# A change to a kernel

A Trainium2 kernel in raw Bass. Each change is traced through the code before it is run; then its result is given, and at the end why.

## The inputs

From the reference program:

~~~python
kernel_name = 'mk_sandwich_d1_jaxref_r4_19b08c'
~~~

The reference program's inputs, by name, type and shape:

~~~text
L0_attn_x: float32 [1, 2048, 512]
L0_attn_Wq: float32 [512, 512]
L0_attn_Wk: float32 [512, 512]
L0_attn_Wv: float32 [512, 512]
L0_attn_Wo: float32 [512, 512]
L0_attn_Wbeta: float32 [512, 16]
L0_attn_ln_w: float32 [16, 32]
L0_attn_ln_b: float32 [16, 32]
L0_attn_Wg1: float32 [512, 32]
L0_attn_Wg2: float32 [32, 512]
L0_attn_norm_w: float32 [512]
L0_ffn_gate_w: float32 [512, 1536]
L0_ffn_up_w: float32 [512, 1536]
L0_ffn_down_w: float32 [1536, 512]
L0_ffn_gate_scale: float32 [1536]
L0_ffn_up_scale: float32 [1536]
L0_ffn_down_scale: float32 [512]
~~~

## The kernel

This version passes the check below. Parts that the changes do not touch are left out, as marked.

~~~python
from contextlib import ExitStack
import numpy as np
import concourse.bass as bass
from concourse import mybir
F32 = mybir.dt.float32
F32R = mybir.dt.float32r
I32 = mybir.dt.int32
ALU = mybir.AluOpType
ACT = mybir.ActivationFunctionType
AX_X = mybir.AxisListType.X
P = 128
T, D = 2048, 512
H, DH = 16, 32
CH = 16
DG = 32
I = 1536
NT = T // P
NC = P // CH
KD = D // P
MI = I // P
RM = 2
NR = MI // RM
PAIR = 2 * P
# ... lines 24 to 29 stand in the diff
C_CHM = C_TRI + 64
C_ROW = C_CHM + 64
# ... lines 32 to 39 stand in the diff
        self.sem, self.names, self.next = sem, names.split(), 0
    def one(self, name):
        assert self.names[self.next] == name, (name, self.names[self.next])
        self.next = (self.next + 1) % len(self.names)
        return self.sem, 1
    def at(self, name, n):
        return len(self.names) * n + self.names.index(name) + 1
def begun(n):
    return not isinstance(n, int) or n >= 0
def build(nc, x, wq, wk, wv, wo, wbeta, wg1, wg2, norm_w, ln_w, ln_b, gate_w, up_w, down_w,
          gate_s, up_s, down_s, ln_wf, ln_bf, consts, out):
    ctx = ExitStack()
    with ctx:
        def sb(name, cols, dt=F32, rows=P):
            return ctx.enter_context(nc.sbuf_tensor(name, [rows, cols], dt))
        def sem(name):
            return ctx.enter_context(nc.semaphore(name))
# ... lines 57 to 60 left out
        nw, gs, us = sb("nw", KD), sb("gs", MI), sb("us", MI)
        ds = sb("ds", D)
        bR = sb("bR", 64)
        wF, bF, wbF = sb("wF", 4), sb("bF", 4), sb("wbF", 4)
        wK, w2K = sb("wK", 64), sb("w2K", 64)
        cst = sb("cst", NCONST)
        ident = cst[:, C_ID:C_ID + P]
        xt, xnT = sb("xt", D), sb("xnT", D)
        xn = dv = rT = sb("xn_dv_rT", D)
        qtok = kn = thT = sb("q_kn_th", D)
# ... lines 71 to 100 stand in the diff
        st["y"] = sb("st_y", 6)
        mv = {n: sb(f"mv_{n}", 2) for n in "pafy"}
        ve = {n: sb(f"ve_{n}", 1) for n in "pafy"}
# ... lines 104 to 106 left out
        kss, rk = sb("kss", H), sb("rk", H)
        qss, rq = sb("qss", H), sb("rq", H)
        oss, ro = sb("oss", H), sb("ro", H)
        pause = sb("pause", 1)
# ... lines 111 to 119 stand in the diff
        s_wk, s_wv, s_wq, s_wo = sem("s_wk"), sem("s_wv"), sem("s_wq"), sem("s_wo")
        s_stage = [sem(f"s_stage{n}") for n in range(len(wst))]
        s_magic, s_shift, s_quant = sem("s_magic"), sem("s_shift"), sem("s_quant")
        s_mask = sem("s_mask")
        s_zero = sem("s_zero")
        s_setup = sem("s_setup")
        s_x, s_out = sem("s_x"), sem("s_out")
        s_xr = [sem(f"s_xr{s}") for s in range(2)]
# ... lines 128 to 147 stand in the diff
        tail_g = Steps(sem("tail_g"), "ra nba rf nbf")
        pair_t = Steps(sem("pair_t"), "xT0 xT1")
        pair_a = Steps(sem("pair_a"), "xh x1h")
        pair_v = Steps(sem("pair_v"), "xl")
        ffn_t = Steps(sem("ffn_t"), "g u")
# ... lines 153 to 159 stand in the diff
        x_t = x.rearrange("(t p) d -> t p d", p=P)
        out_t = out.rearrange("(t p) d -> t p d", p=P)
        def rows(t):
            return t[:, :].rearrange("p (m e) -> p m e", e=DH)
        def heads(t):
            return t[:, :].rearrange("p (h e) -> p h e", e=DH)
        def wide(t, n=DH):
            return t.unsqueeze(2).broadcast_to([t.shape[0], t.shape[1], n])
        def feat(t):
            return t[:, :].rearrange("p (lo m c) -> p m lo c", lo=2, c=CH)
        def bdk(s):
            return BDk[s][:, :].rearrange("p (m gp r) -> p m gp r", gp=2, r=64)
# ... lines 172 to 178 stand in the diff
            for t in range(FILL):
# ... lines 180 to 189 left out
        def rounds(t, s, h):
# ... lines 191 to 199 stand in the diff
        UNITS = 3 * MI
        def units(t, j):
            c = NC * t + j if isinstance(t, int) else -1
            return [u for u in range(c * 3 // 2, (c + 1) * 3 // 2) if u < UNITS] if c >= 0 else []
        def last_units(t, j):
            return units(t, j - 1) if j else units(t - 1, NC - 1) if isinstance(t, int) and t else []
        block = ctx.enter_context(nc.Block())
        @block.sync
        def _(sp):
            def stage(u):
                src = (gate_w, up_w, down_w)[u % 3]
# ... lines 211 to 231 left out
            def body(t, s, h):
                norm, prep, scan, post, tail = live(t)
# ... lines 234 to 252 left out
        def _(pe):
            mm = nc.tensor.matmul
# ... lines 255 to 258 left out
            def turn(dst, src, one):
                for g in range(4):
                    ins = nc.tensor.transpose(dst[:, g * P:(g + 1) * P], src[:, g * P:(g + 1) * P], ident)
                ins.then_inc(*one)
# ... lines 263 to 274 left out
                    pe.wait_ge(prep_v.sem, prep_v.at("em", t - 1))
# ... lines 276 to 294 left out
                pe.wait_ge(prep_a.sem, prep_a.at("qT", t))
                turn(PA[1], qtok, prep_t.one("qT2"))
            def prep_vv(t):
                pe.wait_ge(prep_v.sem, prep_v.at("qR", t))
# ... lines 299 to 307 left out
                pe.wait_ge(prep_v.sem, prep_v.at("kR", t))
# ... lines 309 to 311 left out
            def prep_cen(t):
                pe.wait_ge(prep_a.sem, prep_a.at("rT", t))
                mm(PA[0][:, :], cst[:, C_CEN:C_CEN + P], rT[:, :], start=True, stop=True).then_inc(*prep_t.one("cen"))
            def prep_brow(t):
                pe.wait_ge(prep_v.sem, prep_v.at("rR", t))
                mm(PA[0][:, 0:P], cst[:, C_REP:C_REP + P], bx[:, :], start=True, stop=True).then_inc(*prep_t.one("brow"))
            def read_state(n, j, s):
# ... lines 319 to 322 left out
                if begun(c - 1):
# ... lines 324 to 330 stand in the diff
                    pe.wait_ge(diag_a.sem, diag_a.at(f"q{j // 4}", n))
                if begun(c - 1):
                    pe.wait_ge(scan_a.sem, scan_a.at("qh", c - 1))
                for gh in range(2):
                    for gp in range(2):
# ... lines 336 to 353 stand in the diff
                pe.wait_ge(post_v.sem, post_v.at("ogT", n))
# ... lines 355 to 403 left out
            def body(t, s, h):
                norm, prep, scan, post, tail = live(t)
                o = 1 - s
                ffn = rounds(t, s, h)
                for j in range(NC):
# ... lines 409 to 438 left out
                            ffn_u(*ffn[2])
# ... lines 440 to 446 stand in the diff
                        if s and is_pair(h - 1):
                            pair_xT(h - 1)
                    if j == 3 and prep:
# ... lines 450 to 482 left out
        def _(act):
            fn = nc.scalar.activation
# ... lines 485 to 494 left out
                    act.wait_ge(prep_v.sem, prep_v.at("thR", t - 1))
# ... lines 496 to 502 left out
                    act.wait_ge(prep_v.sem, prep_v.at("bx", t - 1))
# ... lines 504 to 507 left out
                    act.wait_ge(prep_v.sem, prep_v.at("rR", t - 1))
# ... lines 509 to 514 left out
            def prep_BDk(t, s):
                act.wait_ge(prep_t.sem, prep_t.at("kT1", t))
                if begun(NC * (t - 1) - 1):
                    act.wait_ge(scan_t.sem, scan_t.at("kh", NC * (t - 1) - 1))
                for h in range(4):
                    q = slice(32 * h, 32 * h + 32)
# ... lines 521 to 526 stand in the diff
                    ins = fn(rT[:, m * P:(m + 1) * P], PA[0][:, m * P:(m + 1) * P], ACT.Identity,
                             scale=wF[:, m:m + 1], bias=wbF[:, m:m + 1])
                ins.then_inc(*prep_a.one("rT"))
            def prep_th(t):
                act.wait_ge(prep_t.sem, prep_t.at("gate", t))
                fn(thT[:, :], PA[1][:, :], ACT.Tanh, scale=0.5).then_inc(*prep_a.one("th"))
            def diag_q(n, half, s):
                act.wait_ge(prep_a.sem, prep_a.at("qT", n))
                if begun(NC * (n - 1) + 4 * half + 3):
                    act.wait_ge(scan_t.sem, scan_t.at("qs", NC * (n - 1) + 4 * half + 3))
                for h in range(4):
                    q = slice(32 * h, 32 * h + 32)
                    ins = fn(bdq[q, half, :, :, own(h)],
                             qT[s][q, :].rearrange("p (g f j c) -> p f g j c", g=4, f=2, j=4)[:, half], ACT.Copy)
                ins.then_inc(*diag_a.one(f"q{half}"))
# ... lines 542 to 548 stand in the diff
                act.wait_ge(scan_t.sem, scan_t.at("qa", NC * n + j))
                if j == 0:
                    if begun(n - 2):
                        act.wait_ge(post_v.sem, post_v.at("n", n - 2))
                fn(chunk_cols(qhR[s], j), QH[:, 0:64].rearrange("p (gh e) -> p gh e", gh=2), ACT.Copy)\
                    .then_inc(*scan_a.one("qh"))
            def post_qsq(n, s):
                act.wait_ge(scan_a.sem, scan_a.at("qh", NC * n + NC - 1))
# ... lines 557 to 560 left out
                act.wait_ge(post_v.sem, post_v.at("og", n))
# ... lines 562 to 591 left out
            def pair_x1h(p):
# ... lines 593 to 595 left out
                for k in range(2):
                    ins = fn(x1h[k][:, :], x1[k][:, :], ACT.Copy)
                ins.then_inc(*pair_a.one("x1h"))
# ... lines 599 to 607 stand in the diff
                ins.then_inc(*ffn_a.one("silu"))
            def ffn_fh(p, r):
                c = NR * p + r
# ... lines 611 to 614 left out
            def body(t, s, h):
                norm, prep, scan, post, tail = live(t)
# ... lines 617 to 619 left out
                for j in range(NC):
                    if scan and (prep or j + 1 < NC):
                        act.wait_ge(scan_t.sem, scan_t.at("kh", NC * t + j))
                        if j + 1 < NC:
                            chunk_q(t, j + 1, s)
# ... lines 625 to 630 stand in the diff
# ... lines 631 to 635 left out
                    if j == 1:
                        if tail:
                            tail_xf(t - 2, s, h - 1)
                        if prep:
                            prep_q(t + 1)
# ... lines 641 to 646 stand in the diff
                            prep_ksq(t + 1)
                    if j == 3:
                        if prep:
# ... lines 650 to 652 left out
# ... lines 653 to 658 stand in the diff
                            post_osq(t - 1)
                        if prep:
                            diag_q(t + 1, 0, o)
                    if j == 5:
                        if prep:
                            prep_BDk(t + 1, o)
                        if 2 in ffn:
# ... lines 666 to 671 stand in the diff
# ... lines 672 to 684 left out
            def prologue():
# ... lines 686 to 692 left out
# ... lines 693 to 698 stand in the diff
# ... lines 699 to 701 left out
# ... lines 702 to 776 stand in the diff
# ... lines 777 to 779 left out
            def fin_ry(n):
                pool.wait_ge(fin_v.sem, fin_v.at("yve", n))
# ... lines 782 to 818 stand in the diff
                        if fin:
                            fin_ry(2 * (h - 2) + 1)
                        if norm:
# ... lines 822 to 832 stand in the diff
                pool.wait_ge(s_const, 16)
                norm_rs(0)
# ... lines 835 to 842 stand in the diff
            tt, ts, stt = nc.vector.tensor_tensor, nc.vector.tensor_scalar, nc.vector.scalar_tensor_tensor
            red = nc.vector.tensor_reduce
            def add_eps(dst, src, eps, one):
                ts(dst, src, eps, None, ALU.add).then_inc(*one)
            def norm_stats(src, k, steps, names, n):
                a, b, c, d = names
                nc.vector.bn_stats(st[k][:, :], src).then_inc(*steps.one(a))
                dve.wait_ge(steps.sem, steps.at(a, n))
                nc.vector.memset(pause[:, :], 0.0)
                nc.vector.bn_aggr(mv[k][:, :], st[k][:, :]).then_inc(*steps.one(b))
                dve.wait_ge(steps.sem, steps.at(b, n))
                ts(nm[k][:, :], mv[k][:, 0:1], -1.0, None, ALU.mult).then_inc(*steps.one(c))
# ... lines 855 to 858 left out
# ... lines 859 to 866 stand in the diff
                    dve.wait_ge(prep_t.sem, prep_t.at("brow", t - 1))
                for gh in range(2):
                    e = bt[:, :].rearrange("p (gp gh h) -> p gh gp h", gp=2, gh=2)[:, gh]
# ... lines 870 to 872 left out
                ins.then_inc(*prep_v.one("bx"))
            def turn(dst, src, one):
# ... lines 875 to 882 stand in the diff
                dve.wait_ge(prep_t.sem, prep_t.at("qT2", t))
                tt(heads(kn), heads(PA[0]), wide(rk[:, :]), ALU.mult).then_inc(*prep_v.one("kn"))
            def prep_d(t):
                dve.wait_ge(prep_v.sem, prep_v.at("kn", t))
                dve.wait_ge(prep_t.sem, prep_t.at("v", t))
# ... lines 888 to 897 stand in the diff
            def prep_eta(t, s):
                dve.wait_ge(prep_t.sem, prep_t.at("brow", t))
                tt(em.rearrange("p (m h) -> p m h", h=8), PA[0][:, 0:P].rearrange("p (m h) -> p m h", h=8),
                   cst[:, C_ROW:C_ROW + 8].unsqueeze(1).broadcast_to([P, 16, 8]), ALU.mult).then_inc(*prep_v.one("em"))
                dve.wait_ge(prep_v.sem, prep_v.at("em", t))
                red(etaR[:, s * 16:(s + 1) * 16], em.rearrange("p (m h) -> p m h", h=8), AX_X, ALU.add)\
                    .then_inc(*prep_v.one("er"))
                dve.wait_ge(prep_v.sem, prep_v.at("er", t))
                tt(etaM[:, s * 32:(s + 1) * 32].rearrange("p (m gp) -> p m gp", gp=2),
                   wide(etaR[:, s * 16:(s + 1) * 16], 2),
                   cst[:, C_GPM:C_GPM + 2].unsqueeze(1).broadcast_to([P, 16, 2]), ALU.mult).then_inc(*prep_v.one("eM"))
            def g2(t, w=DH):
                return t.rearrange("p (gh e) -> p gh e", e=w)
# ... lines 911 to 953 stand in the diff
                tt(S, S, dS.rearrange("p (g e) -> p g e", e=DH), ALU.add).then_inc(*scan_v.one("S"))
# ... lines 955 to 974 stand in the diff
            def post_ogT(n):
                dve.wait_ge(post_v.sem, post_v.at("on", n))
                nc.vector.transpose(feat(ogT), rows(o2)).then_inc(*post_v.one("ogT"))
# ... lines 978 to 1001 left out
            def ffn_fl(p, r):
                dve.wait_ge(ffn_a.sem, ffn_a.at("fh", NR * p + r))
                tt(fl[:, :], f[:, :], fh[:, :].bitcast(F32), ALU.subtract).then_inc(*low_v.one("fl"))
# ... lines 1005 to 1016 left out
            def magic(u):
# ... lines 1018 to 1020 left out
                m = wmg[u % 2]
                ts(m[:, :].bitcast(I32), wst[u % 3][:, :].bitcast(I32), 0x7F800000, 0x00400000,
# ... lines 1023 to 1028 stand in the diff
                    .then_inc(s_quant, 1)
            def body(t, s, h):
                norm, prep, scan, post, tail = live(t)
# ... lines 1032 to 1034 left out
                for j in range(NC):
                    if scan:
                        scan_front(t, j, s)
                        scan_back(t, j, s)
                    if j == 0 and post:
# ... lines 1040 to 1045 stand in the diff
                        ffn_f(*ffn[1])
                    if j == 4 and prep:
# ... lines 1048 to 1060 left out
                    if j == 0:
                        if tail:
                            tail_x1(t - 2, s)
                        if 0 in ffn:
# ... lines 1065 to 1070 stand in the diff
                        if fin:
                            fin_stats(2 * (h - 2))
                        if prep:
                            prep_kss(t + 1)
                    if j == 3:
                        if prep:
                            prep_qR(t + 1, o)
                        if fin:
# ... lines 1079 to 1084 stand in the diff
                            prep_d(t + 1)
                        if post:
# ... lines 1087 to 1091 left out
                            x_stats(t + 2)
# ... lines 1093 to 1098 stand in the diff
                            fin_out(2 * (h - 2) + 1, 1)
                    if j == 7:
                        if prep:
                            prep_eta(t + 1, o)
# ... lines 1103 to 1119 stand in the diff
                prep_qR(0, 0)
                prep_kn(0)
# ... lines 1122 to 1127 stand in the diff
                dve.wait_ge(s_wo, 16)
# ... lines 1129 to 1131 left out
                ins.then_inc(s_setup, 1)
                dve.wait_ge(s_setup, 4)
                dve.wait_ge(s_mask, 2)
            timeline(body, prologue, dve)
def _consts():
    tok = np.arange(P)
    c, gp, h4 = tok % CH, tok // 64, tok // CH % 4
    table = np.zeros((P, NCONST), np.float32)
# ... lines 1140 to 1144 left out
    table[:, C_ROW:C_ROW + 8] = (gp[:, None] == col[None, :] // 4) & (h4[:, None] == col[None, :] % 4)
# ... lines 1146 to 1153 stand in the diff
    a = a.reshape(2, 2, 4, DH).transpose(0, 2, 1, 3)[:, :, None]
    return np.broadcast_to(a, (2, 4, CH, 2, DH)).reshape(P, 2 * DH)
# ... lines 1156 to 1168 left out
    ins = {
        "x": A["L0_attn_x"].reshape(T, D), "wq": columns(A["L0_attn_Wq"]),
        "wk": columns(A["L0_attn_Wk"]), "wv": columns(A["L0_attn_Wv"]),
        "wo": _by_feature(A["L0_attn_Wo"]).reshape(D, D), "wbeta": A["L0_attn_Wbeta"], "wg1": A["L0_attn_Wg1"], "wg2": columns(A["L0_attn_Wg2"]),
        "norm_w": _by_feature(A["L0_attn_norm_w"]).T, "ln_w": _by_row(A["L0_attn_ln_w"]),
        "ln_b": _by_row(A["L0_attn_ln_b"]), "gate_w": blocks(A["L0_ffn_gate_w"], I),
# ... lines 1175 to 1189 left out
~~~

## The check

Each version is built for the chip and then run in the instruction-level simulator with its race detector on. The run must end, and the outputs must be finite and agree with the reference within bounds. A version can fail by a data race, a semaphore race, a deadlock, NaN or inf, wrong values, a read of memory that it has not written, or a refusal by the build. The simulator fills memory that was never written with NaN and refuses most reads of bytes that still belong to an earlier tile. The race detector takes semaphore waits and drains, with what follows from them, as order. Queue order serves between TensorE's matmuls and transposes, except in the row-tile case below; on another engine it does not order a compute instruction's write after an earlier compute instruction's read, whatever the distance. It also counts as data races, when nothing orders them, two engines on one PSUM bank and 32-partition quadrant, reads included; two matmuls from different row tiles of one tiling mode into one bank and quadrant; and two Pool instructions in which different Q7 cores both read or both write the same 16 partitions, the cores being counted from each operand's start partition. A wait on an engine's compute instruction covers its earlier compute instructions. Most reads of SBUF or PSUM bytes last written under another tensor's name are refused, padding included.

## Change 1, to the kernel above

~~~diff
--- before.py
+++ after.py
@@ -24,6 +24,7 @@
 KAPPA = float(DH) ** 0.5
 EPS_LN = 1e-5
 EPS = 1e-6
+PAD = (DH * EPS / 2) ** 0.5
 C_ID = 0
 C_REP = C_ID + P
 C_TRI = C_REP + P
@@ -32,8 +33,9 @@
 C_GPM = C_ROW + 8
 C_HM = C_GPM + 2
 C_NH = C_HM + 4
-C_ONE = C_NH + 16
-C_CEN = C_ONE + 16
+C_ONE = C_NH + 1
+C_EPS = C_ONE + 1
+C_CEN = C_EPS + 3
 NCONST = C_CEN + P
 class Steps:
     def __init__(self, sem, names):
@@ -71,30 +73,30 @@
         g1T = sb("g1T", P, rows=DG)
         bt, bx = sb("bt", H), sb("bx", P)
         etaR, etaM = sb("etaR", 2 * 16), sb("etaM", 2 * 32)
-        qT, qR, rR, kR, thR = ([sb(f"{n}{s}", D) for s in range(2)] for n in ("qT", "qR", "rR", "kR", "thR"))
+        qT, qR, thR = ([sb(f"{n}{s}", D) for s in range(2)] for n in ("qT", "qR", "thR"))
+        rR, kR = sb("rR", D), sb("kR", D)
         BDk = [sb(f"BDk{s}", 2 * NC * 2 * 64) for s in range(2)]
         BDq = sb("BDq", 2 * NC * 2 * 64)
-        BDkR, ATB = sb("BDkR", 2 * P), sb("ATB", P)
+        BDkR = sb("BDkR", NC * P)
+        ATB = sb("ATB", P)
         SQ = sb("SQ", 4 * 48)
         SQv = SQ[:, :].rearrange("p (g e) -> p g e", g=4)
-        S = SQv[:, :, 0:DH]
-        ka, ysq = sb("ka", 2 * 48), sb("ysq", 2 * 33)
-        kav = ka[:, :].rearrange("p (gh e) -> p gh e", gh=2)
-        y, kq = kav[:, :, 0:DH], kav[:, :, DH:48]
-        PR, sums, u = sb("PR", 3 * 64), sb("sums", 8), sb("u", 64)
-        yy = sb("yy", 2 * 64)
-        em = PR[:, 0:P]
-        VX, VE = sb("VX", P), sb("VE", 64)
-        wR = VE
-        ss, rho, re, rec = sb("ss", 2), sb("rho", 2), sb("re", 4), sb("rec", 2)
+        S = SQv[:, :, CH:48]
+        work = sb("work", 5 * 64)
+        Pw, u, g, gy, t_ = (work[:, 64 * n:64 * (n + 1)] for n in range(5))
+        em = work[:, 0:P]
+        mP, dot = sb("mP", 2), sb("dot", 2)
+        VX = sb("VX", P)
+        wR = VX[:, 0:64]
+        sy, rho, rho2, re = sb("sy", 6), sb("rho", 2), sb("rho2", 2), sb("re", 4)
         qhR = [sb(f"qhR{s}", D) for s in range(2)]
         x1 = [sb(f"x1{s}", D) for s in range(2)]
         x1h = [sb(f"x1h{s}", D) for s in range(2)]
         o1, o2 = sb("o1", D), sb("o2", D)
         ogT = o1
         xh, xl = sb("xh", KD * PAIR, F32R), sb("xl", KD * PAIR, F32R)
+        fh, fl = sb("fh", D, F32R), sb("fl", D, F32R)
         f = sb("f", D)
-        fh, fl = sb("fh", D, F32R), sb("fl", D, F32R)
         yb = sb("yb", D)
         xn2 = [sb(f"xn2{s}", D) for s in range(2)]
         st = {n: sb(f"st_{n}", 6) for n in "paf"}
@@ -111,9 +113,9 @@
         wst = [x1h[0], x1h[1], xn2[1]]
         wmg = [yb, f]
         bank = [ctx.enter_context(nc.psum_tensor(f"bank{n}", [P, 512], F32)) for n in range(8)]
-        KA, dS = bank[0][:, 0:96], bank[0][:, 128:256]
+        KA, dS = bank[0][:, 0:100], bank[0][:, 128:256]
         KAv = KA.rearrange("p (gh e) -> p gh e", gh=2)
-        KH = KAv[:, :, 0:DH]
+        kq, KH, pads = KAv[:, :, 0:CH], KAv[:, :, CH:48], KAv[:, :, 48:50]
         QH = bank[1]
         PA, G, U4, Y = bank[2:4], bank[4], bank[5], bank[6:8]
         s_const, s_small = sem("s_const"), sem("s_small")
@@ -128,20 +130,20 @@
         norm_v = Steps(sem("norm_v"), "stats mv nm veps")
         norm_g = Steps(sem("norm_g"), "rs nb")
         norm_a = Steps(sem("norm_a"), "xn")
-        prep_v = Steps(sem("prep_v"), "kss kse qR kn d kR bx rR thR em er eM")
+        prep_v = Steps(sem("prep_v"), "kss qR kn d kR bx qb rR thR em er eM")
         prep_a = Steps(sem("prep_a"), "xnT q ksq qT BDk g1 beta rT th")
         prep_t = Steps(sem("prep_t"), "xnT q k qT1 qT2 v kT2 kT1 g1 beta dT gate cen brow")
-        prep_g = Steps(sem("prep_g"), "rk b1 qb")
+        prep_g = Steps(sem("prep_g"), "kse rk b1")
         diag_a = Steps(sem("diag_a"), "q0 q1")
+        kdiag_a = Steps(sem("kdiag_a"), "k0 k1 k2 k3")
         chunk_a = Steps(sem("chunk_a"), "q")
-        chunk_g = Steps(sem("chunk_g"), "kR at")
         scan_t = Steps(sem("scan_t"), "kh qs upd qa")
-        scan_v = Steps(sem("scan_v"), "y p ysq ry ss py sums u yy h0 h1 g0 g1 t0 t1 vx ve S")
-        scan_g = Steps(sem("scan_g"), "rho rec re")
+        scan_v = Steps(sem("scan_v"), "bn p m at u g0 g1 s0 s1 t0 t1 vx S")
+        scan_g = Steps(sem("scan_g"), "rho rho2 re")
         scan_a = Steps(sem("scan_a"), "qh")
-        post_v = Steps(sem("post_v"), "qss qse n og oss ose on ogT")
+        post_v = Steps(sem("post_v"), "qss n nw o og oss on ogT")
         post_a = Steps(sem("post_a"), "qsq osq")
-        post_g = Steps(sem("post_g"), "rq nw o ro")
+        post_g = Steps(sem("post_g"), "qse rq ose ro")
         tail_t = Steps(sem("tail_t"), "wo")
         tail_v = Steps(sem("tail_v"), "as aa anm ave x1 fs fa fnm fve")
         tail_a = Steps(sem("tail_a"), "xc xf")
@@ -153,7 +155,7 @@
         down_t = Steps(sem("down_t"), "dn")
         ffn_a = Steps(sem("ffn_a"), "silu fh")
         ffn_v = Steps(sem("ffn_v"), "f")
-        low_v, low_g = Steps(sem("low_v"), "fl"), Steps(sem("low_g"), "fl")
+        low_v = Steps(sem("low_v"), "fl")
         fin_v = Steps(sem("fin_v"), "y ys ya ynm yve out")
         fin_g = Steps(sem("fin_g"), "ry nby")
         fin_a = Steps(sem("fin_a"), "yc")
@@ -172,7 +174,7 @@
         bdq = BDq[:, :].rearrange("p (f g j r) -> p f g j r", f=2, g=4, j=4)
         def chunk_cols(t, j):
             return t[:, :].rearrange("p (gh j e) -> p gh j e", gh=2, e=DH)[:, :, j, :]
-        bdkr = BDkR[:, :].rearrange("p (gh r) -> p gh r", gh=2)
+        bdkr = BDkR[:, :].rearrange("p (gh j r) -> p gh j r", gh=2, r=P)
         FILL, DRAIN = 4, 4
         def timeline(body, prologue, eng):
             prologue()
@@ -191,9 +193,7 @@
             plan = [(h - 2, 5), (h - 1, 0), (h - 1, 1)] if s else [(h - 2, 2), (h - 2, 3), (h - 2, 4)]
             return {n: p for n, p in enumerate(plan) if is_pair(p[0])}
         def low(p, r):
-            if r % 3 == 2:
-                return low_v.sem, low_v.at("fl", 2 * p + r // 3)
-            return low_g.sem, low_g.at("fl", 4 * p + (r // 3 * 2 + r % 3))
+            return low_v.sem, low_v.at("fl", NR * p + r)
         def is_pair(p):
             return not isinstance(p, int) or 0 <= p < NT // 2
         atb = ATB[:, :].rearrange("p (gh r) -> p gh r", gh=2)
@@ -324,7 +324,7 @@
                     pe.wait_ge(scan_v.sem, scan_v.at("S", c - 1))
                 for gh in range(2):
                     for gp in range(2):
-                        ins = mm(KAv[gp * 64:(gp + 1) * 64, gh, :], bdk(s)[:, gh * NC + j, gp, :],
+                        ins = mm(KAv[gp * 64:(gp + 1) * 64, gh, 0:48], bdk(s)[:, gh * NC + j, gp, :],
                                  SQv[:, 2 * gh + gp, :], start=True, stop=True, skip_group_check=True)
                 ins.then_inc(*scan_t.one("kh"))
                 if j % 4 == 0:
@@ -336,18 +336,20 @@
                         ins = mm(QH[gp * 64:(gp + 1) * 64, gh * DH:(gh + 1) * DH], bdq[:, j // 4, 2 * gp + gh, j % 4, :],
                                  S[:, 2 * gh + gp, :], start=(gh == 0), stop=False, skip_group_check=True)
                 ins.then_inc(*scan_t.one("qs"))
-            def write_state(n, j):
+            def write_state(n, j, s):
                 c = NC * n + j
-                pe.wait_ge(chunk_g.sem, chunk_g.at("at", c))
+                if j % 2 == 0:
+                    pe.wait_ge(kdiag_a.sem, kdiag_a.at(f"k{j // 2}", n))
                 pe.wait_ge(scan_v.sem, scan_v.at("vx", c))
-                mm(dS[:, 0:64], bdkr[:, 0, :], VX[:, 0:64], start=True, stop=True)
-                pe.wait_ge(scan_v.sem, scan_v.at("ve", c))
-                ins = mm(dS[:, 64:128], bdkr[:, 1, :], VX[:, 64:128], start=True, stop=True)
+                for gh in range(2):
+                    e = slice(gh * 64, (gh + 1) * 64)
+                    ins = mm(dS[:, e], bdkr[:, gh, j % 4, :], VX[:, e], start=True, stop=True)
                 ins.then_inc(*scan_t.one("upd"))
                 for gh in range(2):
                     for gp in range(2):
                         p = slice(gp * 64, (gp + 1) * 64)
-                        ins = mm(QH[p, gh * DH:(gh + 1) * DH], atb[p, gh, :], VE[p, gh * DH:(gh + 1) * DH],
+                        v = slice((2 * gh + gp) * DH, (2 * gh + gp + 1) * DH)
+                        ins = mm(QH[p, gh * DH:(gh + 1) * DH], atb[p, gh, :], VX[p, v],
                                  start=False, stop=True, skip_group_check=True)
                 ins.then_inc(*scan_t.one("qa"))
             def post_wo(n):
@@ -440,7 +442,7 @@
                     if j == 7 and post:
                         post_wo(t - 1)
                     if scan:
-                        write_state(t, j)
+                        write_state(t, j, s)
                     if j == 1:
                         if 0 in ffn:
                             ffn_down(*ffn[0])
@@ -521,6 +523,18 @@
                     ins = fn(bdk(s)[q, :, :, own(h)].rearrange("p m gp c -> p gp m c"),
                              PA[0][q, :].rearrange("p (gp m c) -> p gp m c", gp=2, c=CH), ACT.Copy)
                 ins.then_inc(*prep_a.one("BDk"))
+            def diag_k(t, two):
+                act.wait_ge(prep_v.sem, prep_v.at("kR", t))
+                last = NC * t + 2 * two - 3
+                if begun(last):
+                    act.wait_ge(scan_t.sem, scan_t.at("upd", last))
+                place = slice(two % 2 * 2, two % 2 * 2 + 2)
+                js = slice(2 * two, 2 * two + 2)
+                for h in range(4):
+                    ins = fn(bdkr[:, :, place, h * DH:(h + 1) * DH],
+                             kR[:, :].rearrange("p (gh j e) -> p gh j e", gh=2, e=DH)[:, :, js], ACT.Identity,
+                             scale=cst[:, C_HM + h:C_HM + h + 1])
+                ins.then_inc(*kdiag_a.one(f"k{two}"))
             def prep_rT(t):
                 act.wait_ge(prep_t.sem, prep_t.at("dT", t))
                 for m in range(4):
@@ -542,7 +556,7 @@
             def chunk_q(n, j, s):
                 if j == 0:
                     act.wait_ge(prep_a.sem, prep_a.at("qT", n))
-                fn(SQ[:, :].rearrange("p (gh gp e) -> p gh gp e", gh=2, gp=2)[:, :, :, DH:48],
+                fn(SQ[:, :].rearrange("p (gh gp e) -> p gh gp e", gh=2, gp=2)[:, :, :, 0:CH],
                    qT[s][:, :].rearrange("p (gp gh j c) -> p j gh gp c", gp=2, gh=2, c=CH)[:, j], ACT.Copy)\
                     .then_inc(*chunk_a.one("q"))
             def take_qh(n, j, s):
@@ -599,9 +613,8 @@
             def ffn_silu(p, r):
                 c = NR * p + r
                 act.wait_ge(ffn_t.sem, ffn_t.at("g", c))
-                last = (p, r - 1) if r else (p - 1, NR - 1)
-                if begun(last[0]):
-                    act.wait_ge(*low(*last))
+                if begun(c - 1):
+                    act.wait_ge(low_v.sem, low_v.at("fl", c - 1))
                 for q in range(RM):
                     ins = fn(f[:, q * PAIR:(q + 1) * PAIR], G[:, q * PAIR:(q + 1) * PAIR], ACT.Silu,
                              scale=gs[:, RM * r + q:RM * r + q + 1])
@@ -625,6 +638,8 @@
                         else:
                             chunk_q(t + 1, 0, o)
                     if j == 0:
+                        if scan:
+                            diag_k(t, 1)
                         if prep:
                             prep_xnT(t + 1)
                         if post:
@@ -641,6 +656,8 @@
                         if scan:
                             diag_q(t, 1, s)
                     if j == 2:
+                        if scan:
+                            diag_k(t, 2)
                         if s and is_pair(h - 1):
                             pair_xh(h - 1)
                         if prep:
@@ -653,6 +670,8 @@
                         if fin:
                             fin_yc(2 * (h - 2), 0)
                     if j == 4:
+                        if scan:
+                            diag_k(t, 3)
                         if 1 in ffn:
                             ffn_fh(*ffn[1])
                         if post:
@@ -666,6 +685,7 @@
                             ffn_silu(*ffn[2])
                     if j == 6:
                         if prep:
+                            diag_k(t + 1, 0)
                             prep_rT(t + 1)
                             prep_th(t + 1)
                         if fin:
@@ -693,6 +713,8 @@
                 diag_q(0, 0, 0)
                 prep_BDk(0, 0)
                 prep_g1(0)
+                act.wait_ge(s_const, 16)
+                diag_k(0, 0)
                 act.wait_ge(s_setup, 1)
                 prep_rT(0)
                 prep_th(0)
@@ -702,75 +724,40 @@
         def _(pool):
             tt = nc.gpsimd.tensor_tensor
             def power(dst, src, n, one):
-                tt(dst, src, cst[:, C_NH:C_NH + n], ALU.pow).then_inc(*one)
+                tt(dst, src, cst[:, C_NH:C_NH + 1].broadcast_to([P, n]), ALU.pow).then_inc(*one)
             def scale_bias(k, steps, n, rs_name, nb_name):
                 power(rs[k][:, :], ve[k][:, :], 1, steps.one(rs_name))
                 pool.wait_ge(steps.sem, steps.at(rs_name, n))
                 tt(nb[k][:, :], nm[k][:, :], rs[k][:, :], ALU.mult).then_inc(*steps.one(nb_name))
+            def root(dst, src, eps, steps, add_name, name, n):
+                tt(src, src, cst[:, C_EPS + eps:C_EPS + eps + 1].broadcast_to([P, H]), ALU.add).then_inc(*steps.one(add_name))
+                pool.wait_ge(steps.sem, steps.at(add_name, n))
+                power(dst, src, H, steps.one(name))
             def norm_rs(t):
                 pool.wait_ge(norm_v.sem, norm_v.at("veps", t))
                 scale_bias("p", norm_g, t, "rs", "nb")
-            def ffn_fl(p, r):
-                pool.wait_ge(ffn_a.sem, ffn_a.at("fh", NR * p + r))
-                tt(fl[:, :], f[:, :], fh[:, :].bitcast(F32), ALU.subtract).then_inc(*low_g.one("fl"))
             def prep_rk(t):
-                pool.wait_ge(prep_v.sem, prep_v.at("kse", t))
-                power(rk[:, :], kss[:, :], H, prep_g.one("rk"))
-            def prep_qb(t, s):
-                pool.wait_ge(prep_v.sem, prep_v.at("qR", t))
-                m = qR[s][:, :].rearrange("p (gh j e) -> p gh j e", gh=2, e=DH)
-                tt(m, m, bR[:, :].rearrange("p (gh e) -> p gh e", gh=2).unsqueeze(2).broadcast_to([P, 2, NC, DH]),
-                   ALU.add).then_inc(*prep_g.one("qb"))
+                pool.wait_ge(prep_v.sem, prep_v.at("kss", t))
+                root(rk[:, :], kss[:, :], 0, prep_g, "kse", "rk", t)
             def prep_b1(t):
                 pool.wait_ge(prep_a.sem, prep_a.at("beta", t))
-                tt(bt[:, :], bt[:, :], cst[:, C_ONE:C_ONE + H], ALU.add).then_inc(*prep_g.one("b1"))
-            def chunk_kR(n, j, s):
-                c = NC * n + j
-                if j == 0:
-                    pool.wait_ge(prep_v.sem, prep_v.at("kR", n))
-                if begun(c - 1):
-                    pool.wait_ge(scan_t.sem, scan_t.at("upd", c - 1))
-                for gh in range(2):
-                    k = rows(kR[s])[:, gh * NC + j, :]
-                    ins = tt(bdkr[:, gh, :].rearrange("p (h d) -> p h d", h=4),
-                             k.unsqueeze(1).broadcast_to([P, 4, DH]),
-                             wide(cst[:, C_HM:C_HM + 4]), ALU.mult)
-                ins.then_inc(*chunk_g.one("kR"))
+                tt(bt[:, :], bt[:, :], cst[:, C_ONE:C_ONE + 1].broadcast_to([P, H]), ALU.add).then_inc(*prep_g.one("b1"))
             def scan_rho(n, j, s):
                 c = NC * n + j
-                pool.wait_ge(scan_v.sem, scan_v.at("ss", c))
-                if begun(c - 1):
-                    pool.wait_ge(scan_v.sem, scan_v.at("ve", c - 1))
-                power(rho[:, :], ss[:, :], 2, scan_g.one("rho"))
+                pool.wait_ge(scan_v.sem, scan_v.at("bn", c))
+                power(rho[:, :], sy[:, :].rearrange("p (gh k) -> p gh k", gh=2)[:, :, 2], 2, scan_g.one("rho"))
+                pool.wait_ge(scan_g.sem, scan_g.at("rho", c))
+                tt(rho2[:, :], rho[:, :], rho[:, :], ALU.mult).then_inc(*scan_g.one("rho2"))
                 if j == 0:
                     pool.wait_ge(prep_v.sem, prep_v.at("eM", n))
-                pool.wait_ge(scan_g.sem, scan_g.at("rho", c))
-                m = etaR[:, s * 16:s * 16 + 16].rearrange("p (gh j) -> p gh j", gh=2)[:, :, j]
-                tt(rec[:, :], rho[:, :], m, ALU.mult).then_inc(*scan_g.one("rec"))
                 m = etaM[:, s * 32:s * 32 + 32].rearrange("p (gh j gp) -> p gh j gp", gh=2, gp=2)[:, :, j, :]
                 tt(re[:, :].rearrange("p (gh gp) -> p gh gp", gh=2), wide(rho[:, :], 2), m, ALU.mult).then_inc(*scan_g.one("re"))
-            def chunk_at(n, j):
-                c = NC * n + j
-                pool.wait_ge(scan_v.sem, scan_v.at("y", c))
-                tt(atb.rearrange("p gh (h c) -> p gh h c", c=CH),
-                   kq.unsqueeze(2).broadcast_to([P, 2, 4, CH]),
-                   cst[:, C_TRI:C_TRI + 64].rearrange("p (h c) -> p h c", c=CH).unsqueeze(1)
-                   .broadcast_to([P, 2, 4, CH]), ALU.mult).then_inc(*chunk_g.one("at"))
             def post_rq(n):
-                pool.wait_ge(post_v.sem, post_v.at("qse", n))
-                power(rq[:, :], qss[:, :], H, post_g.one("rq"))
-            def post_nw(n):
-                pool.wait_ge(post_v.sem, post_v.at("n", n))
-                m = o2[:, :].rearrange("p (gh j e) -> p gh j e", gh=2, e=DH)
-                tt(m, m, wK[:, :].rearrange("p (gh e) -> p gh e", gh=2).unsqueeze(2).broadcast_to([P, 2, NC, DH]),
-                   ALU.mult).then_inc(*post_g.one("nw"))
-            def post_o(n, s):
-                pool.wait_ge(post_g.sem, post_g.at("nw", n))
-                pool.wait_ge(prep_g.sem, prep_g.at("qb", n))
-                tt(o2[:, :], o2[:, :], qR[s][:, :], ALU.add).then_inc(*post_g.one("o"))
+                pool.wait_ge(post_v.sem, post_v.at("qss", n))
+                root(rq[:, :], qss[:, :], 1, post_g, "qse", "rq", n)
             def post_ro(n):
-                pool.wait_ge(post_v.sem, post_v.at("ose", n))
-                power(ro[:, :], oss[:, :], H, post_g.one("ro"))
+                pool.wait_ge(post_v.sem, post_v.at("oss", n))
+                root(ro[:, :], oss[:, :], 2, post_g, "ose", "ro", n)
             def tail_ra(n):
                 pool.wait_ge(tail_v.sem, tail_v.at("ave", n))
                 scale_bias("a", tail_g, n, "ra", "nba")
@@ -782,37 +769,22 @@
                 scale_bias("y", fin_g, n, "ry", "nby")
             def body(t, s, h):
                 norm, prep, scan, post, tail = live(t)
-                o = 1 - s
                 fin = s and is_pair(h - 2)
-                ffn = rounds(t, s, h)
                 for j in range(NC):
                     if scan:
                         scan_rho(t, j, s)
-                        chunk_at(t, j)
                     if j == 0 and tail:
                         tail_ra(t - 2)
-                    for u in last_units(t, j):
-                        pool.wait_ge(s_magic, u + 1)
-                        tt(wst[u % 3][:, :], wst[u % 3][:, :], wmg[u % 2][:, :], ALU.add).then_inc(s_shift, 1)
                     if j == 1:
                         if tail:
                             tail_rf(t - 2)
                         if post:
                             post_rq(t - 1)
-                    if j == 2:
-                        if post:
-                            post_nw(t - 1)
                     if j == 3:
                         if fin:
                             fin_ry(2 * (h - 2))
-                        if post:
-                            post_o(t - 1, o)
                         if prep:
                             prep_rk(t + 1)
-                    if j == 4 and 1 in ffn:
-                        ffn_fl(*ffn[1])
-                    if j == 7 and 2 in ffn:
-                        ffn_fl(*ffn[2])
                     if j == 5 and post:
                         post_ro(t - 1)
                     if j == 6:
@@ -822,11 +794,6 @@
                             norm_rs(t + 2)
                         if prep:
                             prep_b1(t + 1)
-                            prep_qb(t + 1, o)
-                    if scan and j + 1 < NC:
-                        chunk_kR(t, j + 1, s)
-                    if prep and j + 1 == NC:
-                        chunk_kR(t + 1, 0, o)
             def prologue():
                 for b in (BDk[0], BDq, BDk[1]):
                     nc.gpsimd.memset(b[:, :], 0.0).then_inc(s_zero, 1)
@@ -835,8 +802,6 @@
                 prep_rk(0)
                 norm_rs(1)
                 prep_b1(0)
-                prep_qb(0, 0)
-                chunk_kR(0, 0, 0)
             timeline(body, prologue, pool)
         @block.vector
         def _(dve):
@@ -859,8 +824,6 @@
             def prep_kss(t):
                 dve.wait_ge(prep_a.sem, prep_a.at("ksq", t))
                 red(kss[:, :], heads(dv), AX_X, ALU.add).then_inc(*prep_v.one("kss"))
-                dve.wait_ge(prep_v.sem, prep_v.at("kss", t))
-                add_eps(kss[:, :], kss[:, :], EPS, prep_v.one("kse"))
             def prep_bx(t):
                 dve.wait_ge(prep_g.sem, prep_g.at("b1", t))
                 if begun(t - 1):
@@ -875,8 +838,6 @@
                 nc.vector.transpose(rows(dst), feat(src)).then_inc(*one)
             def prep_qR(t, s):
                 dve.wait_ge(prep_t.sem, prep_t.at("qT2", t))
-                if begun(t - 2):
-                    dve.wait_ge(post_g.sem, post_g.at("o", t - 2))
                 turn(qR[s], PA[1], prep_v.one("qR"))
             def prep_kn(t):
                 dve.wait_ge(prep_g.sem, prep_g.at("rk", t))
@@ -888,10 +849,12 @@
                 tt(dv[:, :], kn[:, :], PA[1][:, :], ALU.subtract).then_inc(*prep_v.one("d"))
             def prep_kR(t, s):
                 dve.wait_ge(prep_t.sem, prep_t.at("kT2", t))
-                turn(kR[s], PA[1], prep_v.one("kR"))
+                if begun(t - 1):
+                    dve.wait_ge(kdiag_a.sem, kdiag_a.at("k3", t - 1))
+                turn(kR, PA[1], prep_v.one("kR"))
             def prep_rR(t, s):
                 dve.wait_ge(prep_t.sem, prep_t.at("cen", t))
-                turn(rR[s], PA[0], prep_v.one("rR"))
+                turn(rR, PA[0], prep_v.one("rR"))
             def prep_thR(t, s):
                 dve.wait_ge(prep_a.sem, prep_a.at("th", t))
                 turn(thR[s], thT, prep_v.one("thR"))
@@ -911,43 +874,41 @@
             def scan_front(n, j, s):
                 c = NC * n + j
                 dve.wait_ge(scan_t.sem, scan_t.at("kh", c))
-                nc.vector.tensor_copy(ka[:, :], KA).then_inc(*scan_v.one("y"))
-                tt(g2(PR[:, 0:64]), g2(w2K[:, :]), KH, ALU.mult).then_inc(*scan_v.one("p"))
-                dve.wait_ge(scan_v.sem, scan_v.at("y", c))
-                tt(g2(ysq[:, :], 33)[:, :, 0:DH], y, y, ALU.mult).then_inc(*scan_v.one("ysq"))
+                nc.vector.bn_stats(sy[:, :], KAv[:, :, CH:50].rearrange("p gh e -> p e gh")).then_inc(*scan_v.one("bn"))
+                tt(g2(Pw), g2(w2K[:, :]), KH, ALU.mult).then_inc(*scan_v.one("p"))
+                dve.wait_ge(scan_v.sem, scan_v.at("p", c))
+                red(mP[:, :], g2(Pw), AX_X, ALU.add).then_inc(*scan_v.one("m"))
+                tt(atb.rearrange("p gh (h c) -> p gh h c", c=CH),
+                   kq.unsqueeze(2).broadcast_to([P, 2, 4, CH]),
+                   cst[:, C_TRI:C_TRI + 64].rearrange("p (h c) -> p h c", c=CH).unsqueeze(1)
+                   .broadcast_to([P, 2, 4, CH]), ALU.mult).then_inc(*scan_v.one("at"))
+                dve.wait_ge(scan_v.sem, scan_v.at("m", c))
+                stt(out=g2(u), in0=wide(mP[:, :]), scalar=-1.0 / DH, in1=g2(Pw),
+                    op0=ALU.mult, op1=ALU.add).then_inc(*scan_v.one("u"))
+            def scan_back(n, j, s):
+                c = NC * n + j
                 if j == 0:
                     dve.wait_ge(prep_v.sem, prep_v.at("rR", n))
-                tt(g2(PR[:, 128:192]), chunk_cols(rR[s], j), y, ALU.mult).then_inc(*scan_v.one("ry"))
-                dve.wait_ge(scan_v.sem, scan_v.at("ysq", c))
-                red(ss[:, :], g2(ysq[:, :], 33), AX_X, ALU.add).then_inc(*scan_v.one("ss"))
-                dve.wait_ge(scan_v.sem, scan_v.at("p", c))
-                tt(g2(PR[:, 64:128]), g2(PR[:, 0:64]), y, ALU.mult).then_inc(*scan_v.one("py"))
-                dve.wait_ge(scan_v.sem, scan_v.at("py", c))
-                red(sums[:, 0:6], PR[:, :].rearrange("p (g e) -> p g e", e=DH), AX_X, ALU.add)\
-                    .then_inc(*scan_v.one("sums"))
-                dve.wait_ge(scan_v.sem, scan_v.at("sums", c))
-                stt(out=g2(u[:, :]), in0=wide(sums[:, 0:2]), scalar=1.0 / DH, in1=g2(PR[:, 0:64]),
-                    op0=ALU.mult, op1=ALU.subtract).then_inc(*scan_v.one("u"))
-                tt(yy[:, :].rearrange("p (k gh e) -> p k gh e", k=2, gh=2),
-                   sums[:, 2:6].rearrange("p (k gh) -> p k gh", k=2).unsqueeze(3).broadcast_to([P, 2, 2, DH]),
-                   y.unsqueeze(1).broadcast_to([P, 2, 2, DH]), ALU.mult).then_inc(*scan_v.one("yy"))
-            def scan_back(n, j, s):
-                c = NC * n + j
+                dve.wait_ge(scan_v.sem, scan_v.at("u", c))
                 dve.wait_ge(scan_g.sem, scan_g.at("rho", c))
-                r_j = chunk_cols(rR[s], j)
-                for before, after, add, op in (("yy", "h", g2(yy[:, 64:128]), ALU.add), ("h", "g", g2(u[:, :]), ALU.add),
-                                               ("g", "t", r_j, ALU.subtract)):
-                    for gh in range(2):
-                        dve.wait_ge(scan_v.sem, scan_v.at(before if before == "yy" else f"{before}{gh}", c))
-                        e = slice(gh * DH, (gh + 1) * DH)
-                        stt(out=yy[:, e], in0=yy[:, e], scalar=rho[:, gh:gh + 1], in1=add[:, gh, :],
-                            op0=ALU.mult, op1=op).then_inc(*scan_v.one(f"{after}{gh}"))
+                r_j = chunk_cols(rR, j)
+                for gh in range(2):
+                    stt(out=g2(g)[:, gh], in0=g2(u)[:, gh], scalar=rho[:, gh:gh + 1], in1=r_j[:, gh, :],
+                        op0=ALU.mult, op1=ALU.add).then_inc(*scan_v.one(f"g{gh}"))
+                dve.wait_ge(scan_g.sem, scan_g.at("rho2", c))
+                for gh in range(2):
+                    dve.wait_ge(scan_v.sem, scan_v.at(f"g{gh}", c))
+                    stt(out=g2(gy)[:, gh], in0=g2(g)[:, gh], scalar=rho2[:, gh:gh + 1], in1=KH[:, gh, :],
+                        op0=ALU.mult, op1=ALU.mult, accum_out=dot[:, gh:gh + 1]).then_inc(*scan_v.one(f"s{gh}"))
+                for gh in range(2):
+                    dve.wait_ge(scan_v.sem, scan_v.at(f"s{gh}", c))
+                    stt(out=g2(t_)[:, gh], in0=KH[:, gh, :], scalar=dot[:, gh:gh + 1], in1=g2(g)[:, gh],
+                        op0=ALU.mult, op1=ALU.subtract).then_inc(*scan_v.one(f"t{gh}"))
                 dve.wait_ge(scan_v.sem, scan_v.at("t1", c))
                 dve.wait_ge(scan_g.sem, scan_g.at("re", c))
                 tt(VX[:, :].rearrange("p (gh gp e) -> p gh gp e", gh=2, gp=2),
-                   g2(yy[:, 0:64]).unsqueeze(2).broadcast_to([P, 2, 2, DH]),
+                   g2(t_).unsqueeze(2).broadcast_to([P, 2, 2, DH]),
                    g2(re[:, :], 2).unsqueeze(3).broadcast_to([P, 2, 2, DH]), ALU.mult).then_inc(*scan_v.one("vx"))
-                tt(g2(VE[:, :]), g2(yy[:, 0:64]), wide(rec[:, :]), ALU.mult).then_inc(*scan_v.one("ve"))
             def scan_state(n, j):
                 c = NC * n + j
                 dve.wait_ge(scan_t.sem, scan_t.at("upd", c))
@@ -955,20 +916,30 @@
             def post_qss(n):
                 dve.wait_ge(post_a.sem, post_a.at("qsq", n))
                 red(qss[:, :], rows(o1), AX_X, ALU.add).then_inc(*post_v.one("qss"))
-                dve.wait_ge(post_v.sem, post_v.at("qss", n))
-                add_eps(qss[:, :], qss[:, :], DH * EPS, post_v.one("qse"))
             def post_n(n, s):
                 dve.wait_ge(post_g.sem, post_g.at("rq", n))
                 tt(rows(o2), rows(qhR[s]), wide(rq[:, :]), ALU.mult).then_inc(*post_v.one("n"))
+            def prep_qb(t, s):
+                dve.wait_ge(prep_v.sem, prep_v.at("qR", t))
+                m = qR[s][:, :].rearrange("p (gh j e) -> p gh j e", gh=2, e=DH)
+                tt(m, m, bR[:, :].rearrange("p (gh e) -> p gh e", gh=2).unsqueeze(2).broadcast_to([P, 2, NC, DH]),
+                   ALU.add).then_inc(*prep_v.one("qb"))
+            def post_nw(n):
+                dve.wait_ge(post_v.sem, post_v.at("n", n))
+                m = o2[:, :].rearrange("p (gh j e) -> p gh j e", gh=2, e=DH)
+                tt(m, m, wK[:, :].rearrange("p (gh e) -> p gh e", gh=2).unsqueeze(2).broadcast_to([P, 2, NC, DH]),
+                   ALU.mult).then_inc(*post_v.one("nw"))
+            def post_o(n, s):
+                dve.wait_ge(post_v.sem, post_v.at("nw", n))
+                dve.wait_ge(prep_v.sem, prep_v.at("qb", n))
+                tt(o2[:, :], o2[:, :], qR[s][:, :], ALU.add).then_inc(*post_v.one("o"))
             def post_og(n, s):
-                dve.wait_ge(post_g.sem, post_g.at("o", n))
+                dve.wait_ge(post_v.sem, post_v.at("o", n))
                 stt(out=o2[:, :], in0=thR[s][:, :], scalar=1.0, in1=o2[:, :], op0=ALU.add, op1=ALU.mult)\
                     .then_inc(*post_v.one("og"))
             def post_oss(n):
                 dve.wait_ge(post_a.sem, post_a.at("osq", n))
                 red(oss[:, :], rows(o1), AX_X, ALU.add).then_inc(*post_v.one("oss"))
-                dve.wait_ge(post_v.sem, post_v.at("oss", n))
-                add_eps(oss[:, :], oss[:, :], 4 * DH * EPS, post_v.one("ose"))
             def post_on(n):
                 dve.wait_ge(post_g.sem, post_g.at("ro", n))
                 tt(rows(o2), rows(o2), wide(ro[:, :]), ALU.mult).then_inc(*post_v.one("on"))
@@ -1023,6 +994,9 @@
                    ALU.bitwise_and, ALU.bitwise_or).then_inc(s_mask, 1)
                 dve.wait_ge(s_mask, u + 3)
                 ts(m[:, :], m[:, :], 1.5 * 2.0 ** -6, 2.0 ** 20, ALU.max, ALU.mult).then_inc(s_magic, 1)
+            def shift(u):
+                dve.wait_ge(s_magic, u + 1)
+                tt(wst[u % 3][:, :], wst[u % 3][:, :], wmg[u % 2][:, :], ALU.add).then_inc(s_shift, 1)
             def quantize(u):
                 dve.wait_ge(s_shift, u + 1)
                 tt((GW, UW, DW)[u % 3][:, u // 3 * D:(u // 3 + 1) * D], wst[u % 3][:, :], wmg[u % 2][:, :], ALU.subtract)\
@@ -1040,6 +1014,10 @@
                         post_qss(t - 1)
                     if j == 1 and 0 in ffn:
                         ffn_fl(*ffn[0])
+                    if j == 4 and 1 in ffn:
+                        ffn_fl(*ffn[1])
+                    if j == 7 and 2 in ffn:
+                        ffn_fl(*ffn[2])
                     if j == 2 and fin:
                         fin_y(2 * (h - 2), 0, h - 2)
                     if j == 3 and 1 in ffn:
@@ -1065,6 +1043,7 @@
                             ffn_f(*ffn[0])
                     if j == 1 and post:
                         post_n(t - 1, o)
+                        post_nw(t - 1)
                     if j == 2:
                         if s and is_pair(h - 1):
                             pair_xl(h - 1)
@@ -1079,6 +1058,7 @@
                             fin_out(2 * (h - 2), 0)
                             fin_y(2 * (h - 2) + 1, 1, h - 2)
                         if post:
+                            post_o(t - 1, o)
                             post_og(t - 1, o)
                     if j == 4:
                         if prep:
@@ -1093,6 +1073,7 @@
                     if j == 6:
                         if prep:
                             prep_bx(t + 1)
+                            prep_qb(t + 1, o)
                         if 2 in ffn:
                             ffn_f(*ffn[2])
                         if fin:
@@ -1103,17 +1084,19 @@
                         if post:
                             tail_stats(t - 1)
                     for u in last_units(t, j):
+                        shift(u)
                         quantize(u)
                     for u in units(t, j):
                         magic(u)
             def prologue():
                 nc.vector.memset(S, 0.0).then_inc(s_mask, 1)
-                nc.vector.memset(g2(ysq[:, :], 33)[:, :, DH:DH + 1], DH * EPS).then_inc(s_mask, 1)
+                nc.vector.memset(pads[:, :, 0:1], PAD)
+                nc.vector.memset(pads[:, :, 1:2], -PAD).then_inc(s_mask, 1)
                 x_stats(0)
                 dve.wait_ge(s_small, 16 * 11)
                 tt(wbF[:, :], wF[:, :], bF[:, :], ALU.mult).then_inc(s_setup, 1)
-                ts(wK[:, :], wR[:, :], KAPPA, None, ALU.mult).then_inc(s_setup, 1)
-                stt(out=w2K[:, :], in0=wR[:, :], scalar=KAPPA, in1=wR[:, :], op0=ALU.mult, op1=ALU.mult)\
+                ts(wK[:, :], wR, KAPPA, None, ALU.mult).then_inc(s_setup, 1)
+                stt(out=w2K[:, :], in0=wR, scalar=KAPPA, in1=wR, op0=ALU.mult, op1=ALU.mult)\
                     .then_inc(s_setup, 1)
                 x_stats(1)
                 prep_kss(0)
@@ -1122,6 +1105,7 @@
                 prep_d(0)
                 prep_kR(0, 0)
                 prep_bx(0)
+                prep_qb(0, 0)
                 prep_rR(0, 0)
                 prep_thR(0, 0)
                 prep_eta(0, 0)
@@ -1146,8 +1130,10 @@
     table[:, C_ROW:C_ROW + 8] *= KAPPA
     table[:, C_GPM:C_GPM + 2] = gp[:, None] == np.arange(2)[None, :]
     table[:, C_HM:C_HM + 4] = h4[:, None] == np.array([0, 2, 1, 3])[None, :]
-    table[:, C_NH:C_NH + 16] = -0.5
-    table[:, C_ONE:C_ONE + 16] = 1.0
+    table[:, C_NH] = -0.5
+    table[:, C_ONE] = 1.0
+    for n, eps in enumerate((EPS, DH * EPS, 4 * DH * EPS)):
+        table[:, C_EPS + n] = eps
     table[:, C_CEN:C_CEN + P] = np.eye(P) - (tok[:, None] // DH == tok[None, :] // DH) / DH
     return table
 def _by_row(a):
~~~

### Trace

1. Hunks in order.
 - Constants: PAD is added; C_NH and C_ONE shrink to one column; C_EPS takes three.
 - Buffers: `rR` and `kR` become single; BDkR grows to NC*P; SQ puts q columns first and S at CH:48; `work`, `mP`, `dot`, `sy`, `rho2` are new; `wR` is now VX[:, 0:64]; VE, ka, PR, yy, ysq go.
 - PSUM bank 0: KA is 100 columns, gh stride 50, pads at 48:50.
 - Steps strings are rewritten; chunk_g and low_g go, kdiag_a comes.
 - PE: kh writes 0:48, `write_state` reads four bdkr slots and VX only.
 - ACT: `diag_k` is new, `ffn_silu` waits on low_v only.
 - Pool: ffn_fl, prep_qb, chunk_kR, chunk_at, post_nw, post_o and the weight shift leave; `root` and rho2 come.
 - DVE: new scan_front/back; prep_qb, post_nw, post_o, ffn_fl and shift arrive; the `post_g ... "o", t - 2` wait leaves `prep_qR`.

2. Bank 0 layout. KA is [0:100), so gh 0 is 0..49 and gh 1 is 50..99; dS starts at 128, with no overlap. kh writes 0:48 of each, so pads 48, 49, 98, 99 keep their memset data; the Trainium skill's PSUM page says a first matmul clears bits, not data. Both memsets are float32 in PSUM, legal for VectorE. S raises s_mask to 1 and the pads raise it to 2, and `dve.wait_ge(s_mask, 2)` stands before the loop. Closed.

3. Is the arithmetic the same? bn_stats over "p e gh" puts gh 0 at even positions and gh 1 at odd ones, 34 each. Pads ±PAD add 2·DH·EPS/2 = DH·EPS with zero mean, the old seed. With y centred, index 2 stands for a sum of squares, if it holds count times variance. Then g = rho·u + r with u = P − mean, dot = sum of rho²·g·y, and t = y·dot − g. The old form gave y(rho³Σpy + rho²Σry) − rho(P − mean) − r, which is equal. Each stt and tt has one PSUM tensor input (KH or kq). Only the meanings of `accum_out` and of the stats index rest outside the printed lines.

4. Scan ordering at c and c+1. Steps order is bn p m at u, g0 g1 s0 s1 t0 t1 vx, S; the code follows it.
 - sy(c+1) is written after DVE waited rho(c).
 - rho, rho2 and re at c+1 follow bn(c+1), which DVE issues after waiting rho2(c) and re(c).
 - VX is now read by qa too: vx(c+1) follows the wait for kh(c+1), value 4(c+1)+1, which includes qa(c). atb is covered alike.
 - em overlaps Pw and u in `work`; u's read of Pw and g's read of u are waited before vx, and er is waited before eM.
 These close.

5. `diag_k` slots. two=0 of t reuses slots 0, 1, last read at chunk 8t−3, and waits upd 8t−3. two=1 waits 8t−1, two=2 waits 8t+1, two=3 waits 8t+3; each matches its slots' last reader. kR(t+1) waits k3 of t. PE waits k{j//2} at even j. Closed.

6. `root` in place. kss is summed by DVE, rewritten by Pool as kse, then rk waits kse; the next kss follows kn, which waited rk. qss and oss are the same through post_n and post_on. prep_g runs kse, rk, b1 in the prologue (prep_rk(0), prep_b1(0)) and in the body (j 3, j 6). Broadcasting one cst column is an ordinary stride-0 read, and Pool waits s_const first. Closed.

7. `prep_v` order: qb is called straight after prep_bx, in the body at j 6 and in the prologue, so "bx qb" matches. The body call of prep_rR lies in lines left out, so whether the single rR is rewritten only after chunk 7 has read it cannot be seen.

8. The removed wait on qR. Old `prep_qR` held
 `if begun(t - 2): dve.wait_ge(post_g.sem, post_g.at("o", t - 2))`.
 It kept the turn into qR[s] behind the addition that reads qR[s] for tile t−2. The addition is now on DVE. Does DVE's own order replace the wait?
 At j == 3 the body runs `prep_qR(t + 1, o)`, then any fin calls, then `post_o(t - 1, o)` and `post_og(t - 1, o)`. With t = 1, s = 1, o = 0: prep_qR(2, 0) turns tile 2 into qR0, and afterwards post_o(0, 0) executes `tt(o2, o2, qR[s])` on qR0. Tile 0's biased q was put there by the prologue's prep_qR(0, 0) and prep_qb(0, 0). It is replaced before its reader is issued.

9. Do post_o's waits reach the turn? It waits `post_v.at("nw", 0)`, raised by post_nw at j 1, before the turn, and `prep_v.at("qb", 0)`. prep_v has 12 names with qb seventh, so that value is 0·12+7 = 7. The turn for tile 2 raises the value 24+2 = 26. Nothing between them waits for 26: at t = 1, h = 0, so `is_pair(h - 2)` is false and fin adds no wait. The DVE wait on qR(2) is the one in prep_qb, at j 6. An indirect wait would be PE's prep_vv followed by DVE's prep_d on "v", at j 4, also later.
 So a DVE write of qR0 and a later DVE read of qR0 lie next to each other with no semaphore between. The Trainium skill's VectorE page says the drain does not make a same-engine read-after-write safe; the check takes only waits and drains as order.

10. Could order be fine for a middle tile? At t = 8, s = 0, o = 1: prep_qR(9, 1) precedes post_o(7, 1), the same pair on qR1. At t = NT−1 there is no prep, so that body escapes. Every earlier body with both prep and post shows this issue order.

11. Other removals, briefly. The weight shift moved to DVE waits s_magic u+1, and quantize waits s_shift u+1. ffn_silu waits low_v at c−1, and `low` now uses NR·p + r, matching one fl per round, placed at j 1, 4 and 7. post_nw waits n, and post_o waits nw. None of these opens a gap in the printed lines.

12. Weighing. Steps 8 and 9 give an unordered write and read of qR, met at t = 1, j = 3 on every schedule. Even if the queue kept them in order, post_o would add tile t+1's unbiased q, so the values would be wrong as well. The race is raised while the run proceeds, before outputs are compared, so the forecast is a data race, with wrong values as the runner-up.

Verdict before the run: it fails with a data race (chance of passing: 5 in 100).

### Result

The version failed with a data race.

~~~text
RaceCondition: Single-core race (core 0)
READ(qR0) without proper synchronization with prior op WRITE(qR0) which is DVE instruction #274, but this READ is only synchronized with DVE instructions through #272.
Prior Instruction I-6382 : DVE StreamTranspose wait:S[prep_t]>=33 out=[dt.float32@qR0_set:[[512, 128], [1, 512]]] in=[dt.float32@bank3_set:[[512, 128], [16, 16], [256, 2], [1, 16]]]  update:S[prep_v]++1
Current Instruction I-6385 : DVE TensorTensor wait:S[prep_v]>=7 out=[dt.float32@o2_set:[[512, 128], [1, 512]]] in=[dt.float32@o2_set:[[512, 128], [1, 512]], dt.float32@qR0_set:[[512, 128], [1, 512]]] op=AluOpType.add  update:S[post_v]++1
~~~

## Trying a fix

Steps 8 and 9 found this fault: I-6382 is the `prep_qR(2, 0)` turn, DVE instruction #274; I-6385 is `post_o(0, 0)`, synchronized with DVE only through #272. Its prep_v wait of 7 is tile 0's `qb`. The repair puts the addition first and restores the removed wait.

~~~diff
--- before.py
+++ after.py
@@ -839,4 +839,6 @@
             def prep_qR(t, s):
                 dve.wait_ge(prep_t.sem, prep_t.at("qT2", t))
+                if begun(t - 2):
+                    dve.wait_ge(post_v.sem, post_v.at("o", t - 2))
                 turn(qR[s], PA[1], prep_v.one("qR"))
             def prep_kn(t):
@@ -1053,4 +1055,6 @@
                             prep_kss(t + 1)
                     if j == 3:
+                        if post:
+                            post_o(t - 1, o)
                         if prep:
                             prep_qR(t + 1, o)
@@ -1059,5 +1063,4 @@
                             fin_y(2 * (h - 2) + 1, 1, h - 2)
                         if post:
-                            post_o(t - 1, o)
                             post_og(t - 1, o)
                     if j == 4:
~~~

`post_o(t - 1, o)` now reads tile t-1's biased q before `prep_qR(t + 1, o)` overwrites it, and the turn waits for that addition's `o`. The addition needs only `nw` from j 1 and an old `qb`, so no cycle arises; `post_v` still runs nw, o, og. Remaining risk: a later race or wrong values that the early stop hid, in the stats index, `accum_out` or left-out lines. Chance of passing: 87 in 100.

The patched version passed the check.

The pass confirms that the reordered addition and the restored wait together cure the fault; neither was run alone, and the patched version was not run on a chip. The addition stays on DVE, as the change intended. Nothing of the move is given up: the turn for tile t+1 follows the addition for tile t−1, as it did before the change. The printed lines show no other place to mend. The risks that the forecast feared did not appear.

## Why change 1 failed

A compute engine's refill of a double-buffered tile must come after the last read of the old tile, and a wait or a drain must order the two. While the addition ran on Pool, the dropped `post_g` wait in `prep_qR` held the turn until that read was done.

The fault is not the check's alone: the Trainium skill's VectorE page says the DRAIN does not make a same-engine read-after-write safe. By the code, the values are wrong even with the two in order (not run).

The trace in hindsight. Steps 8 and 9 decided it: the reversed issue order at t = 1 and the waits that reach only the older tile. One clause of step 3 is false, without bearing on the verdict: not each stt and tt has a PSUM input, since those that write u, g and VX read only SBUF; at most one is what holds. Two clauses of step 1 are also inexact, again without bearing: `write_state` reads `atb` besides the bdkr slots and VX, and DVE already ran `ffn_fl` for every third round before the change. Step 3 left the meaning of `accum_out` and of the bn_stats index to unprinted facts, and step 7 left the single rR to left-out lines. The patched version keeps both pieces of code, so within the check those doubts close; nothing is settled there about the chip.

To carry over. When a consumer of a double-buffered tile moves to the engine that refills the buffer and a guard wait is dropped, check in the loop body that the old tile's read is issued before the refill, and that a wait or a drain, direct or by way of other engines, still orders them.
